# Set-up of the Pool engine's constant tables and the semaphore waits between Pool and the vector engine ahead of the slot tables

A Trainium2 kernel in raw Bass, reviewed for correctness before it was run.

## The reference

~~~python
import numpy as np
import jax
import jax.numpy as jnp
def _softmax(x, axis=-1):
    return jax.nn.softmax(x, axis=axis)
def _gelu(x):
    return jax.nn.gelu(x, approximate=True)
def _silu(x):
    return jax.nn.silu(x)
def _sigmoid(x):
    return jax.nn.sigmoid(x)
def _layernorm(x, axis=-1, eps=1e-05):
    m = jnp.mean(x, axis=axis, keepdims=True)
    v = jnp.var(x, axis=axis, keepdims=True)
    return (x - m) / jnp.sqrt(v + eps)
def _scatter_add(tgt, idx, src, axis=0):
    return tgt.at[idx].add(src)
def _segment_sum(src, seg, n):
    return jax.ops.segment_sum(src, seg, n)
kernel_name = 'mk_gnn_preln_d4_gnn_r64_beb694'
def setup_inputs(seed: int=0):
    np.random.seed(seed)
    _w = jnp.asarray
    def _rec_inputs():
        import jax
        import jax.numpy as jnp
        _gk = jax.random.key(seed)
        x = -0.0003929 + 0.9999 * jax.random.normal(jax.random.fold_in(_gk, 1), (512, 512), jnp.float32)
        src = jax.random.randint(jax.random.fold_in(_gk, 2), (8192,), 0, 512, jnp.int32)
        dst = jnp.minimum((512 * jax.random.uniform(jax.random.fold_in(_gk, 3), (8192,)) ** 2.0).astype(jnp.int32), 32767)
        _o = jnp.argsort(dst, stable=True)
        src = src[_o]
        dst = dst[_o]
        edge_attr_8 = -4.48278e-06 + 1.00019 * jax.random.normal(jax.random.fold_in(_gk, 12), (8192, 8), jnp.float32)
        return (x, src, dst, edge_attr_8)
    x, src, dst, edge_attr_8 = _rec_inputs()
    def _L0_gnn_setup():
        import jax, jax.numpy as jnp
        import numpy as np
        L, C, H, E = (512, 512, 8, 16384)
        D = C // H
        HID = 1024
        EPS = 1e-05
        def _ln(x, g, b):
            mu = jnp.mean(x, axis=-1, keepdims=True)
            var = jnp.var(x, axis=-1, keepdims=True)
            return (x - mu) * jax.lax.rsqrt(var + EPS) * g + b
        def _sparse_attention(z, row, col, bias, Wq, bq, Wk, bk, Wv, bv, Wo, bo):
            q = (z @ Wq + bq).reshape(L, H, D)
            k = (z @ Wk + bk).reshape(L, H, D)
            v = (z @ Wv + bv).reshape(L, H, D)
            scale = 1.0 / jnp.sqrt(jnp.asarray(D, z.dtype))
            scores = jnp.einsum('ehd,ehd->eh', q[row], k[col]) * scale + bias
            m = jax.ops.segment_max(scores, row, num_segments=L)
            p = jnp.exp(scores - m[row])
            ssum = jax.ops.segment_sum(p, row, num_segments=L)
            alpha = p / ssum[row]
            out = jax.ops.segment_sum(alpha[:, :, None] * v[col], row, num_segments=L)
            return out.reshape(L, C) @ Wo + bo
        key = jax.random.key(seed)
        ks = jax.random.split(key, 12)
        s = 0.02
        inp = {'x': jax.random.normal(ks[0], (L, C), jnp.float32), 'row_index': jnp.sort(jax.random.randint(ks[1], (E,), 0, L)), 'col_index': jax.random.randint(ks[2], (E,), 0, L), 'att_bias': jax.random.normal(ks[3], (E, H), jnp.float32), 'Wq': jax.random.normal(ks[4], (C, C), jnp.float32) * s, 'bq': jnp.zeros((C,), jnp.float32), 'Wk': jax.random.normal(ks[5], (C, C), jnp.float32) * s, 'bk': jnp.zeros((C,), jnp.float32), 'Wv': jax.random.normal(ks[6], (C, C), jnp.float32) * s, 'bv': jnp.zeros((C,), jnp.float32), 'Wo': jax.random.normal(ks[7], (C, C), jnp.float32) * s, 'bo': jnp.zeros((C,), jnp.float32), 'ln1_g': jnp.ones((C,), jnp.float32), 'ln1_b': jnp.zeros((C,), jnp.float32), 'ln2_g': jnp.ones((C,), jnp.float32), 'ln2_b': jnp.zeros((C,), jnp.float32), 'W1': jax.random.normal(ks[8], (C, HID), jnp.float32) * s, 'b1': jnp.zeros((HID,), jnp.float32), 'W2': jax.random.normal(ks[9], (HID, C), jnp.float32) * s, 'b2': jnp.zeros((C,), jnp.float32)}
        return inp
    _L0_gnn_all = _L0_gnn_setup()
    _L0_gnn_in = {k: v for k, v in _L0_gnn_all.items() if k in ('Wq', 'bq', 'Wk', 'bk', 'Wv', 'bv', 'Wo', 'bo', 'ln1_g', 'ln1_b', 'ln2_g', 'ln2_b', 'W1', 'b1', 'W2', 'b2')}
    del _L0_gnn_all
    def _L1_gnn_setup():
        import jax, jax.numpy as jnp
        import numpy as np
        N, E, D = (50000, 6250, 512)
        EPS = 1e-05
        key = jax.random.key(seed)
        ks = jax.random.split(key, 5)
        scale = 1.0 / np.sqrt(D)
        x = jax.random.normal(ks[0], (N, D), dtype=jnp.float32)
        edge_index = jax.random.randint(ks[1], (2, E), 0, N, dtype=jnp.int32)
        W_l = jax.random.normal(ks[2], (D, D), dtype=jnp.float32) * scale
        b_l = jnp.zeros((D,), dtype=jnp.float32)
        W_r = jax.random.normal(ks[3], (D, D), dtype=jnp.float32) * scale
        gamma = jnp.ones((D,), dtype=jnp.float32)
        beta = jnp.zeros((D,), dtype=jnp.float32)
        return {'x': x, 'edge_index': edge_index, 'W_l': W_l, 'b_l': b_l, 'W_r': W_r, 'gamma': gamma, 'beta': beta}
    _L1_gnn_all = _L1_gnn_setup()
    _L1_gnn_in = {k: v for k, v in _L1_gnn_all.items() if k in ('W_l', 'b_l', 'W_r', 'gamma', 'beta')}
    del _L1_gnn_all
    def _L2_gnn_setup():
        import jax, jax.numpy as jnp
        import numpy as np
        N_NODES = 10000
        def gcn_conv(x, edge_index, W, b):
            n = x.shape[0]
            loop = jnp.arange(n)
            src = jnp.concatenate([edge_index[0], loop])
            dst = jnp.concatenate([edge_index[1], loop])
            deg = jax.ops.segment_sum(jnp.ones_like(dst, dtype=x.dtype), dst, num_segments=n)
            dinv = jnp.where(deg > 0, jax.lax.rsqrt(deg), 0.0)
            norm = dinv[src] * dinv[dst]
            h = x @ W
            msg = h[src] * norm[:, None]
            out = jax.ops.segment_sum(msg, dst, num_segments=n)
            return out + b
        key = jax.random.key(seed)
        k1, k2, k3, k4 = jax.random.split(key, 4)
        c = [512, 1024, 512]
        x = jax.random.normal(k1, (N_NODES, c[0]), dtype=jnp.float32)
        edge_index = jax.random.randint(k2, (2, 2500), 0, N_NODES, dtype=jnp.int64)
        W1 = jax.random.normal(k3, (c[0], c[1]), dtype=jnp.float32) / np.sqrt(c[0])
        b1 = jnp.zeros((c[1],), dtype=jnp.float32)
        W2 = jax.random.normal(k4, (c[1], c[2]), dtype=jnp.float32) / np.sqrt(c[1])
        b2 = jnp.zeros((c[2],), dtype=jnp.float32)
        return {'x': x, 'edge_index': edge_index, 'W1': W1, 'b1': b1, 'W2': W2, 'b2': b2}
    _L2_gnn_all = _L2_gnn_setup()
    _L2_gnn_in = {k: v for k, v in _L2_gnn_all.items() if k in ('W1', 'b1', 'W2', 'b2')}
    del _L2_gnn_all
    def _L3_gnn_setup():
        import jax, jax.numpy as jnp
        import numpy as np
        N, D, E = (50000, 512, 6250)
        LN_EPS = 1e-05
        key = jax.random.key(seed)
        ks = jax.random.split(key, 8)
        x = jax.random.normal(ks[0], (N, D), dtype=jnp.float32)
        edge_index = jax.random.randint(ks[1], (2, E), 0, N, dtype=jnp.int64)
        s = 1.0 / np.sqrt(D)
        W1 = jax.random.uniform(ks[2], (D, D), jnp.float32, -s, s)
        b1 = jax.random.uniform(ks[3], (D,), jnp.float32, -s, s)
        W2 = jax.random.uniform(ks[4], (D, D), jnp.float32, -s, s)
        b2 = jax.random.uniform(ks[5], (D,), jnp.float32, -s, s)
        eps = jnp.zeros((), dtype=jnp.float32)
        gamma = jnp.ones((D,), dtype=jnp.float32)
        beta = jnp.zeros((D,), dtype=jnp.float32)
        return {'x': x, 'edge_index': edge_index, 'eps': eps, 'W1': W1, 'b1': b1, 'W2': W2, 'b2': b2, 'gamma': gamma, 'beta': beta}
    _L3_gnn_all = _L3_gnn_setup()
    _L3_gnn_in = {k: v for k, v in _L3_gnn_all.items() if k in ('eps', 'W1', 'b1', 'W2', 'b2', 'gamma', 'beta')}
    del _L3_gnn_all
    return {'x': x, 'src': src, 'dst': dst, 'edge_attr_8': edge_attr_8, 'L0_gnn_Wq': _L0_gnn_in['Wq'], 'L0_gnn_bq': _L0_gnn_in['bq'], 'L0_gnn_Wk': _L0_gnn_in['Wk'], 'L0_gnn_bk': _L0_gnn_in['bk'], 'L0_gnn_Wv': _L0_gnn_in['Wv'], 'L0_gnn_bv': _L0_gnn_in['bv'], 'L0_gnn_Wo': _L0_gnn_in['Wo'], 'L0_gnn_bo': _L0_gnn_in['bo'], 'L0_gnn_ln1_g': _L0_gnn_in['ln1_g'], 'L0_gnn_ln1_b': _L0_gnn_in['ln1_b'], 'L0_gnn_ln2_g': _L0_gnn_in['ln2_g'], 'L0_gnn_ln2_b': _L0_gnn_in['ln2_b'], 'L0_gnn_W1': _L0_gnn_in['W1'], 'L0_gnn_b1': _L0_gnn_in['b1'], 'L0_gnn_W2': _L0_gnn_in['W2'], 'L0_gnn_b2': _L0_gnn_in['b2'], 'L1_gnn_W_l': _L1_gnn_in['W_l'], 'L1_gnn_b_l': _L1_gnn_in['b_l'], 'L1_gnn_W_r': _L1_gnn_in['W_r'], 'L1_gnn_gamma': _L1_gnn_in['gamma'], 'L1_gnn_beta': _L1_gnn_in['beta'], 'L2_gnn_W1': _L2_gnn_in['W1'], 'L2_gnn_b1': _L2_gnn_in['b1'], 'L2_gnn_W2': _L2_gnn_in['W2'], 'L2_gnn_b2': _L2_gnn_in['b2'], 'L3_gnn_eps': _L3_gnn_in['eps'], 'L3_gnn_W1': _L3_gnn_in['W1'], 'L3_gnn_b1': _L3_gnn_in['b1'], 'L3_gnn_W2': _L3_gnn_in['W2'], 'L3_gnn_b2': _L3_gnn_in['b2'], 'L3_gnn_gamma': _L3_gnn_in['gamma'], 'L3_gnn_beta': _L3_gnn_in['beta']}
def reference(x, src, dst, edge_attr_8, L0_gnn_Wq, L0_gnn_bq, L0_gnn_Wk, L0_gnn_bk, L0_gnn_Wv, L0_gnn_bv, L0_gnn_Wo, L0_gnn_bo, L0_gnn_ln1_g, L0_gnn_ln1_b, L0_gnn_ln2_g, L0_gnn_ln2_b, L0_gnn_W1, L0_gnn_b1, L0_gnn_W2, L0_gnn_b2, L1_gnn_W_l, L1_gnn_b_l, L1_gnn_W_r, L1_gnn_gamma, L1_gnn_beta, L2_gnn_W1, L2_gnn_b1, L2_gnn_W2, L2_gnn_b2, L3_gnn_eps, L3_gnn_W1, L3_gnn_b1, L3_gnn_W2, L3_gnn_b2, L3_gnn_gamma, L3_gnn_beta):
    import jax
    import jax.numpy as jnp
    def _L0_gnn_ref(x, att_bias, Wq, bq, Wk, bk, Wv, bv, Wo, bo, ln1_g, ln1_b, ln2_g, ln2_b, W1, b1, W2, b2, row_index, col_index):
        import jax, jax.numpy as jnp
        import numpy as np
        L, C, H, E = (512, 512, 8, 16384)
        D = C // H
        HID = 1024
        EPS = 1e-05
        def _ln(x, g, b):
            mu = jnp.mean(x, axis=-1, keepdims=True)
            var = jnp.var(x, axis=-1, keepdims=True)
            return (x - mu) * jax.lax.rsqrt(var + EPS) * g + b
        def _sparse_attention(z, row, col, bias, Wq, bq, Wk, bk, Wv, bv, Wo, bo):
            q = (z @ Wq + bq).reshape(L, H, D)
            k = (z @ Wk + bk).reshape(L, H, D)
            v = (z @ Wv + bv).reshape(L, H, D)
            scale = 1.0 / jnp.sqrt(jnp.asarray(D, z.dtype))
            scores = jnp.einsum('ehd,ehd->eh', q[row], k[col]) * scale + bias
            m = jax.ops.segment_max(scores, row, num_segments=L)
            p = jnp.exp(scores - m[row])
            ssum = jax.ops.segment_sum(p, row, num_segments=L)
            alpha = p / ssum[row]
            out = jax.ops.segment_sum(alpha[:, :, None] * v[col], row, num_segments=L)
            return out.reshape(L, C) @ Wo + bo
        z = _ln(x, ln1_g, ln1_b)
        att = _sparse_attention(z, row_index, col_index, att_bias, Wq, bq, Wk, bk, Wv, bv, Wo, bo)
        x = x + att
        z = _ln(x, ln2_g, ln2_b)
        ff = jax.nn.silu(z @ W1 + b1) @ W2 + b2
        return x + ff
    def _L1_gnn_ref(x, edge_index, W_l, b_l, W_r, gamma, beta):
        import jax, jax.numpy as jnp
        import numpy as np
        N, E, D = (50000, 6250, 512)
        EPS = 1e-05
        n = x.shape[0]
        src, dst = (edge_index[0], edge_index[1])
        agg = jax.ops.segment_sum(x[src], dst, num_segments=n)
        cnt = jax.ops.segment_sum(jnp.ones((src.shape[0],), x.dtype), dst, num_segments=n)
        mean_agg = agg / jnp.maximum(cnt, 1.0)[:, None]
        h = mean_agg @ W_l.T + b_l + x @ W_r.T
        mu = jnp.mean(h, axis=0)
        var = jnp.var(h, axis=0)
        h = (h - mu) * jax.lax.rsqrt(var + EPS) * gamma + beta
        return jax.nn.relu(h) + x
    def _L2_gnn_ref(x, edge_index, W1, b1, W2, b2):
        import jax, jax.numpy as jnp
        import numpy as np
        N_NODES = 10000
        def gcn_conv(x, edge_index, W, b):
            n = x.shape[0]
            loop = jnp.arange(n)
            src = jnp.concatenate([edge_index[0], loop])
            dst = jnp.concatenate([edge_index[1], loop])
            deg = jax.ops.segment_sum(jnp.ones_like(dst, dtype=x.dtype), dst, num_segments=n)
            dinv = jnp.where(deg > 0, jax.lax.rsqrt(deg), 0.0)
            norm = dinv[src] * dinv[dst]
            h = x @ W
            msg = h[src] * norm[:, None]
            out = jax.ops.segment_sum(msg, dst, num_segments=n)
            return out + b
        h = jax.nn.relu(gcn_conv(x, edge_index, W1, b1))
        h = jax.nn.relu(gcn_conv(h, edge_index, W2, b2))
        return h
    def _L3_gnn_ref(x, edge_index, eps, W1, b1, W2, b2, gamma, beta):
        import jax, jax.numpy as jnp
        import numpy as np
        N, D, E = (50000, 512, 6250)
        LN_EPS = 1e-05
        i, j = (edge_index[0], edge_index[1])
        agg = jax.ops.segment_sum(x[j], i, num_segments=x.shape[0])
        h = (1.0 + eps) * x + agg
        h = jax.nn.relu(h @ W1.T + b1)
        h = h @ W2.T + b2
        mu = jnp.mean(h, axis=-1, keepdims=True)
        var = jnp.var(h, axis=-1, keepdims=True)
        out = (h - mu) * jax.lax.rsqrt(var + LN_EPS) * gamma + beta
        return out
    edge_index = jnp.stack([src, dst])
    h = jnp.maximum(_layernorm(x, axis=-1), 0.0)
    x = x + _L0_gnn_ref(h, edge_attr_8, L0_gnn_Wq, L0_gnn_bq, L0_gnn_Wk, L0_gnn_bk, L0_gnn_Wv, L0_gnn_bv, L0_gnn_Wo, L0_gnn_bo, L0_gnn_ln1_g, L0_gnn_ln1_b, L0_gnn_ln2_g, L0_gnn_ln2_b, L0_gnn_W1, L0_gnn_b1, L0_gnn_W2, L0_gnn_b2, src, dst)
    h = jnp.maximum(_layernorm(x, axis=-1), 0.0)
    x = x + _L1_gnn_ref(h, edge_index, L1_gnn_W_l, L1_gnn_b_l, L1_gnn_W_r, L1_gnn_gamma, L1_gnn_beta)
    h = jnp.maximum(_layernorm(x, axis=-1), 0.0)
    x = x + _L2_gnn_ref(h, edge_index, L2_gnn_W1, L2_gnn_b1, L2_gnn_W2, L2_gnn_b2)
    h = jnp.maximum(_layernorm(x, axis=-1), 0.0)
    x = x + _L3_gnn_ref(h, edge_index, L3_gnn_eps, L3_gnn_W1, L3_gnn_b1, L3_gnn_W2, L3_gnn_b2, L3_gnn_gamma, L3_gnn_beta)
    return x
_drawn_inputs = setup_inputs
def setup_inputs(seed=0):
    import zlib
    import numpy as np
    out = dict(_drawn_inputs(seed))
    spreads = {'L0_gnn_bq': (0.0, 0.8),
     'L0_gnn_bk': (0.0, 2.0),
     'L0_gnn_bv': (0.0, 0.307),
     'L0_gnn_bo': (0.0, 0.1),
     'L0_gnn_ln1_g': (1.0, 0.6),
     'L0_gnn_ln1_b': (0.0, 0.758),
     'L0_gnn_ln2_g': (1.0, 0.6),
     'L0_gnn_ln2_b': (0.0, 0.8),
     'L0_gnn_b1': (0.0, 0.429),
     'L0_gnn_b2': (0.0, 0.1),
     'L1_gnn_b_l': (0.0, 2.0),
     'L1_gnn_gamma': (1.0, 0.2),
     'L1_gnn_beta': (0.0, 0.292),
     'L2_gnn_b1': (0.0, 0.39),
     'L2_gnn_b2': (0.0, 0.306),
     'L3_gnn_gamma': (1.0, 0.2),
     'L3_gnn_beta': (0.0, 0.1)}
    factors = {'L0_gnn_Wq': 7.602,
     'L0_gnn_Wk': 7.372,
     'L3_gnn_b1': 24.412,
     'L3_gnn_b2': 8.0,
     'edge_attr_8': 2.878}
    for name, (base, spread) in spreads.items():
        noise = np.random.default_rng([zlib.crc32(name.encode()), seed]).standard_normal(out[name].shape)
        drawn = base * np.exp(spread * noise) if base else spread * noise
        out[name] = jnp.asarray(drawn.astype(out[name].dtype))
    for name, factor in factors.items():
        out[name] = (out[name] * factor).astype(out[name].dtype)
    return out
~~~

## The kernel before

This version passed the check below.

Parts that the change does not touch are left out, as marked.

~~~python
from collections import namedtuple
from contextlib import ExitStack
import concourse.bass as bass
from concourse import mybir
ALU = mybir.AluOpType
ACT = mybir.ActivationFunctionType
AX = mybir.AxisListType
F32 = mybir.dt.float32
F32R = mybir.dt.float32r
BF16 = mybir.dt.bfloat16
F16 = mybir.dt.float16
I32 = mybir.dt.int32
U16 = mybir.dt.uint16
P = 128
N = 512
D = 512
F = 1024
H = 8
DH = D // H
E = 8192
NT = N // P
FT = F // P
ET = E // P
BW = 14
NBK = -(-N // BW)
KW = H + 1
BROWS = BW * KW
BLOCKS = P // BW
TAKEN = BLOCKS * BW
LEFT = P - TAKEN
assert NT * TAKEN + NT * LEFT == N and LEFT * NT <= BW and NBK == NT * BLOCKS + 1
SLOTS = 100
GROUP = 4
NG = SLOTS // GROUP
RING = 2
ACC = 4
STAGES = 3
FIXED = SLOTS - GROUP
MAX_TRIPS = -(-(ET * NBK - FIXED) // GROUP)
FLOOR = -3e38
ENDS, PICK, NEEDS = 130, 200, 400
LN_EPS = 1e-5
NO_EDGE = -1e30
HIGHEST = 3e38
UNITS = NT * H // 2
HELD = 8
W_SHIFT = 60.0
TINY = 1e-37
COLS = {}
# ... lines 50 to 52 left out
N_COLS = sum(t for _, t in COLS.values())
ROWS = ("bv", "bo", "b2_0", "b2_2", "b2_3", "gamma3", "beta3")
Place = namedtuple("Place", ("full", "rounded"))
def gnn_kernel(nc, x, src, dst, bias, eps, cols, rows, wq, wk, wv, wo, w1_0, w2_0,
               wl_t, wr_t, w1_2, w2_2, w1_3t, w2_3t, out):
    ctx = ExitStack()
    with ctx:
        def sb(name, shape, dt=F32):
            return ctx.enter_context(nc.sbuf_tensor(name, shape, dt))
# ... lines 62 to 65 left out
        def sem(name):
            return ctx.enter_context(nc.semaphore(name))
# ... lines 68 to 167 left out
        LAST_BANKS = (3, 0, 1, 2)
# ... lines 169 to 186 left out
        acc = ctx.enter_context(nc.psum_tensor("acc", [P, ACC * N], F32))
        bank = [acc[:, i * N:(i + 1) * N] for i in range(ACC)]
        bank += [ctx.enter_context(nc.psum_tensor(f"bank{i}", [P, N], F32)) for i in range(ACC, 8)]
        S = {name: sem(name) for name in (
            "x_in0", "x_in1", "x_in2", "x_in3", "src_in", "dst_in", "bias_in", "cols_in", "rows_in", "eps_in",
            "wq_in", "wk_in", "wv_in",
            "wo_in", "w1_0_in", "w1_0_hi", "w1_0_lo", "w2_0_in", "w2_0_hi", "w2_0_lo", "w_lr_in", "w_lr_hi",
            "w_lr_lo", "w1_2_in", "w1_2_hi", "w1_2_lo", "w2_2_in", "w2_2_hi", "w2_2_lo", "w_3_in", "w_3_hi",
            "w_3_lo", "hi_scalar", "lo_vector", "wo_hi", "wo_lo", "base_ready",
            "rcnt_ready", "dinv_ready", "c1_parts_ready", "loops_added", "c2_hi_ready", "mean_ready",
            "out_done", "vector_order", "scalar_order", "pool_order", "consts", "tables",
            "eps_column", "ln_var", "ln_std", "ln_coef", "h_ready", "z_ready",
            "bias_top", "bias_turned", "bias_column", "bias_spread", "bias_low", "lows_mm", "lows_ready", "weights_exp", "turned", "t_ready",
            "x_sums", "z_scalar", "meets_ready", "ranks_mm", "ranks_ready", "ends_mm", "ends_ready", "rounds_ready", "slots_ready", "slots_mm",
            "picks_ready", "rows_ready", "picks_mm", "weights_mm", "weights_read", "round_steps", "built", "pair_mm", "pair_steps",
            "evacuated", "staged", "b_out0", "b_out1", "b_out2", "c2_in", "qkv_mm",
            "qkv_ready",
            "c1_ready", "no_edge_ready", "bv_in", "b_ready", "qk_steps", "st_mm", "lows_found", "e_ready", "e_turned",
            "p_ready", "pv_mm", "x_again", "att_ready", "wo_mm", "ff1_mm",
            "ff1_ready", "ff2_mm", "deg_mm", "deg_diag", "deg_parts", "deg_std", "third_added", "loop_steps", "c2_turned", "c2_ready",
            "agg1_mm", "lin1_mm", "bn_var", "bn_std", "bn_coef", "bn_ready", "back_mm", "y_ready",
            "agg2_mm", "agg2_ready", "gcn1_mm", "gcn1_ready", "gcn2_mm", "gcn2_ready", "agg2b_mm", "agg3_mm",
            "agg3_ready", "gin1_mm", "gin1_ready", "gin2_mm", "b2_rows", "out_ready")}
        parts, made = {}, {"hi_scalar": 0, "lo_vector": 0}
        for name, tiles in (("att", NT), ("ff_in", NT), ("ff_mid", FT), ("h1", NT), ("h1_t", NT), ("mean", NT), ("y", NT),
                            ("gcn_in", NT), ("gcn_mid", FT), ("gcn_out", NT), ("h3", NT), ("gin_in", NT),
                            ("gin_mid", NT)):
            hi_by, lo_by = "scalar", "vector"
            hi_by, lo_by = "hi_" + hi_by, "lo_" + lo_by
            parts[name] = (hi_by, made[hi_by], lo_by, made[lo_by])
            made[hi_by] += tiles
            made[lo_by] += tiles
        qkv_group = [g for g, steps in enumerate([7, 4, 3] + [2] * 13 + [0, 2, 0, 2, 0, 2, 0] + [2]) for _ in range(steps)]
        Z_BANKS = (3, 0, 4, 5)
        LAST_V = range(3 * NT - 2, 3 * NT)
        assert qkv_group[NT * LAST_V[0] - 1] + RING < NG - 1
        chunk_w = bank[4][:, 0:H * GROUP]
        def block_parts(n):
            b = NBK - 1 - n
            if b == NBK - 1:
                return [((t, slice(TAKEN, P)), t * LEFT, LEFT) for t in range(NT)]
            first = b % BLOCKS
            return [((b // BLOCKS, slice(first, first + (BW - 1) * BLOCKS + 1, BLOCKS)), 0, BW)]
        def blocks_out(k, b):
            return 16 * sum(len(block_parts(i)) for i in range(k, b, STAGES))
        block = ctx.enter_context(nc.Block())
        @block.sync
        def _(sp):
            for t in range(NT):
                sp.dma_start(x_sb[:, t, :], x[t * P:(t + 1) * P, :]).then_inc(S[f"x_in{t}"], 16)
            sp.dma_start(wslot[:, 0, :, :], k_major(wq)).then_inc(S["wq_in"], 16)
            sp.dma_start(wslot[:, 1, :, :], k_major(wk)).then_inc(S["wk_in"], 16)
            sp.dma_start(wslot[:, 2, :, :], k_major(wv)).then_inc(S["wv_in"], 16)
            sp.dma_start(row_bc[:, 0, :], rows[0:1, :].partition_broadcast(P)).then_inc(S["bv_in"], 16)
            for b in range(NBK):
                sp.wait_ge(S["staged"], b + 1)
                for (t, nodes), first, n in block_parts(b):
                    sp.dma_start(by_head[nodes, t, :, :],
                                 stage[first * KW:(first + n) * KW, b % STAGES, :]
                                 ).then_inc(S[f"b_out{b % STAGES}"], 16)
            for k in range(STAGES):
                sp.wait_ge(S[f"b_out{k}"], blocks_out(k, NBK))
            sp.sem_inc(S["b_ready"], 1)
            sp.wait_ge(S["weights_read"], 2)
            sp.dma_start(wslot[:, 3, :, :], k_major(wo)).then_inc(S["wo_in"], 16)
            for n in range(1, len(ROWS)):
                sp.dma_start(row_bc[:, n, :], rows[n:n + 1, :].partition_broadcast(P)
                             ).then_inc(S["rows_in"], 16)
            sp.wait_ge(S["st_mm"], UNITS)
            sp.dma_start(c2, counts).then_inc(S["c2_in"], 16)
            for t in range(NT):
                sp.dma_start(x_sb[:, t, :], x[t * P:(t + 1) * P, :]).then_inc(S["x_again"], 16)
            sp.wait_ge(S["c2_in"], 16)
            sp.wait_ge(S["pv_mm"], 2 * NT)
            def load(name, matrix, half=None):
                to = weights[name][0].full
                if half is not None:
                    to = to[:, half * NT:(half + 1) * NT, :]
                elif matrix.shape[1] == F:
                    to = to.rearrange("p (k a) n -> p k (a n)", a=2)
                sp.dma_start(to, k_major(matrix)).then_inc(S[name + "_in"], 16)
            load("w1_0", w1_0)
            load("w2_0", w2_0)
            sp.wait_ge(S["ff1_mm"], FT)
            load("w_lr", wl_t, 0)
            load("w_lr", wr_t, 1)
            sp.wait_ge(S["ff2_mm"], NT)
            load("w1_2", w1_2)
            sp.wait_ge(S["lin1_mm"], NT)
            load("w2_2", w2_2)
            sp.wait_ge(S["gcn1_mm"], FT)
            load("w_3", w1_3t, 0)
            load("w_3", w2_3t, 1)
            for t in range(NT):
                sp.wait_ge(S["out_ready"], t + 1)
                sp.dma_start(out[t * P:(t + 1) * P, :], z_sb[:, t, :]).then_inc(S["out_done"], 16)
            sp.wait_ge(S["out_done"], 16 * NT)
        @block.gpsimd
        def _(pool):
            nc.gpsimd.iota(steps[:, :], [[1, 1 + SLOTS]], base=0, channel_multiplier=0,
                           allow_small_or_imprecise_dtypes=True).then_inc(S["tables"], 1)
            nc.gpsimd.memset(ident[:, :], 0.0).then_inc(S["pool_order"], 1)
            nc.gpsimd.memset(ones[:, :], 1.0).then_inc(S["pool_order"], 1)
            pool.wait_ge(S["pool_order"], 2)
            nc.gpsimd.affine_select(out=ident[:, :], in_=ident[:, :], compare_op=ALU.not_equal, fill=1.0,
                                    base=0, pattern=[[-1, P]], channel_multiplier=1).then_inc(S["consts"], 1)
            nc.gpsimd.affine_select(out=before[:, :], in_=ones[:, :], compare_op=ALU.is_gt, fill=0.0,
                                    base=0, pattern=[[1, P]], channel_multiplier=-1).then_inc(S["consts"], 1)
            nc.gpsimd.iota(low_f, [[-BW, NBK + 1]], base=(NBK - 1) * BW, channel_multiplier=0,
                           allow_small_or_imprecise_dtypes=True).then_inc(S["tables"], 2)
            nc.gpsimd.iota(need_c[:, :], [[0, 1]], base=-NBK, channel_multiplier=1,
                           allow_small_or_imprecise_dtypes=True).then_inc(S["tables"], 1)
            nc.gpsimd.memset(wp[:, :, 0, H:].bitcast(F32), 1.0).then_inc(S["tables"], 1)
            nc.gpsimd.memset(wp[:, :, 1, H:].bitcast(F32), 0.0).then_inc(S["tables"], 1)
            node_of = iota_f[:, :].rearrange("p (t c) -> p t c", t=NT)
            for t in range(NT):
                nc.gpsimd.iota(node_of[:, t, 0:TAKEN].rearrange("p (i j) -> p i j", j=BLOCKS),
                               [[1, BW], [BW, BLOCKS]], base=t * TAKEN, channel_multiplier=0,
                               allow_small_or_imprecise_dtypes=True).then_inc(S["tables"], 1)
            nc.gpsimd.iota(node_of[:, :, TAKEN:], [[LEFT, NT], [1, LEFT]], base=NT * TAKEN, channel_multiplier=0,
                           allow_small_or_imprecise_dtypes=True).then_inc(S["tables"], 1)
        @block.scalar
        def _(act):
            act.dma_start(idx_dst, dst.rearrange("(t p) -> t p", p=P)).then_inc(S["dst_in"], 16)
            act.dma_start(att_b, bias).then_inc(S["bias_in"], 16)
            act.dma_start(idx_src, src.rearrange("(t p) -> t p", p=P)).then_inc(S["src_in"], 16)
            act.dma_start(col[:, :], cols).then_inc(S["cols_in"], 16)
            act.dma_start(gin_c[:, :], eps.rearrange("(a b) -> a b", a=1).partition_broadcast(P)
                          ).then_inc(S["eps_in"], 16)
            def ln_std(n, t):
                act.wait_ge(S["ln_var"], n * NT + t + 1)
                nc.scalar.activation(std[:, t:t + 1], mv[:, t, 1:2], ACT.Sqrt, bias=eps_c[:, 0:1]
                                     ).then_inc(S["ln_std"], 1)
            def twice(name, t, whole, hi, source, function, done, between=None, **kw):
                nc.scalar.activation(hi.rounded[:, t, :], source, function, **kw).then_inc(S[parts[name][0]], 1)
                if between:
                    between()
                nc.scalar.activation(whole.full[:, t, :], source, function, **kw).then_inc(S[done], 1)
            def ln_relu_parts(n, name, whole, hi, done, ahead=False):
                for t in range(NT):
                    if t == 0 or not ahead:
                        ln_std(n, t)
                    act.wait_ge(S["ln_coef"], n * NT + t + 1)
                    twice(name, t, whole, hi, x_sb[:, t, :], ACT.Relu, done,
                          between=(lambda: ln_std(n, t + 1)) if ahead and t < NT - 1 else None,
                          bias=shift[:, t:t + 1], scale=rstd[:, t:t + 1])
            def ln_relu(n, to, done):
                for t in range(NT):
                    ln_std(n, t)
                    act.wait_ge(S["ln_coef"], n * NT + t + 1)
                    nc.scalar.activation(to[:, t, :], x_sb[:, t, :], ACT.Relu, bias=shift[:, t:t + 1],
                                         scale=rstd[:, t:t + 1]).then_inc(S[done], 1)
            def weight_hi(name, q):
                part = slice(q * FT // 4, (q + 1) * FT // 4)
                lo, hi = weights[name]
                nc.scalar.copy(hi.rounded[:, part, :], lo.full[:, part, :]).then_inc(S[name + "_hi"], 1)
            def to_t(done, banks, to=t_sb, gain=None, offset=None):
                for t in range(NT):
                    act.wait_ge(S["turned"], done + t + 1)
                    kw = {}
                    if gain:
                        kw = dict(bias=colp(offset, t), scale=colp(gain, t))
                    nc.scalar.activation(to[:, t, :], bank[banks + t][:, :], ACT.Identity, **kw
                                         ).then_inc(S["t_ready"], 1)
            act.wait_ge(S["eps_column"], 1)
            act.sem_inc(S["evacuated"], 2)
            def ln_stds(n):
                act.wait_ge(S["ln_var"], n * NT + NT)
                nc.scalar.activation(std[:, :], mv[:, :, 1], ACT.Sqrt, bias=eps_c[:, 0:1]).then_inc(S["ln_std"], NT)
            nc.scalar.activation(std[:, 0:1], eps_c[:, :], ACT.Exp).then_inc(S["scalar_order"], 1)
            for t in range(2):
                act.wait_ge(S[f"x_in{t}"], 16)
                nc.scalar.activation(h_sb[:, t, :], x_sb[:, t, :], ACT.Identity, accum_out=x_sums[:, t:t + 1]
                                     ).then_inc(S["x_sums"], 1)
            act.wait_ge(S["x_sums"], 2)
            nc.scalar.activation(x_means[:, :], x_sums[:, :], ACT.Copy, scale=-1.0 / D).then_inc(S["x_sums"], 1)
            act.wait_ge(S["x_sums"], 3)
            for t in range(2):
                nc.scalar.activation(h_sb[:, t, :], x_sb[:, t, :], ACT.Square, bias=x_means[:, t:t + 1],
                                     accum_out=x_squares[:, t:t + 1]).then_inc(S["x_sums"], 1)
            nc.scalar.activation(mv[:, 0:2, 0], x_means[:, :], ACT.Copy, scale=-1.0).then_inc(S["ln_var"], 1)
            act.wait_ge(S["x_sums"], 5)
            nc.scalar.activation(mv[:, 0:2, 1], x_squares[:, :], ACT.Copy, scale=1.0 / D).then_inc(S["ln_var"], 1)
            act.wait_ge(S["bias_low"], 1)
            for h in range(H):
                nc.scalar.activation(att_b[:, h, :], att_b[:, h, :], ACT.Exp, bias=bmax_all[0:ET, h:h + 1]
                                     ).then_inc(S["weights_exp"], 1)
            act.wait_ge(S["scalar_order"], 1)
            nc.scalar.activation(std[:, 0:1], eps_c[:, :], ACT.Sqrt).then_inc(S["scalar_order"], 1)
            act.wait_ge(S["scalar_order"], 2)
            ln_stds(0)
            act.wait_ge(S["ln_coef"], NT)
            for t in range(NT):
                nc.scalar.activation(h_sb[:, t, :], x_sb[:, t, :], ACT.Relu, bias=shift[:, t:t + 1],
                                     scale=rstd[:, t:t + 1]).then_inc(S["h_ready"], 1)
            ln_stds(1)
            act.wait_ge(S["ln_coef"], 2 * NT)
            for t in (2, 3):
                nc.scalar.activation(z_sb[:, t, :], h_sb[:, t, :], ACT.Identity, bias=shift[:, t:t + 1],
                                     scale=rstd[:, t:t + 1]).then_inc(S["z_scalar"], 1)
            act.wait_ge(S["cols_in"], 16)
            def z_turned(t):
                act.wait_ge(S["turned"], t + 1)
                nc.scalar.activation(t_sb[:, t, :], bank[Z_BANKS[t]][:, :], ACT.Identity, bias=colp("ln1_b", t),
                                     scale=colp("ln1_g", t)).then_inc(S["t_ready"], 1)
            def clear(b):
                nc.scalar.copy(bank[b][0:BROWS, :], zero_c[0:BROWS, :].broadcast_to([BROWS, N])
                               ).then_inc(S["evacuated"], 1)
            z_turned(0)
            z_turned(1)
            act.wait_ge(S["t_ready"], 2)
            clear(Z_BANKS[0])
            z_turned(2)
            z_turned(3)
            clear(Z_BANKS[1])
            act.wait_ge(S["ends_ready"], 1)
            for b in range(NBK):
                if b % 8 == 0:
                    _, pairs_end = nc.values_load_multi_w_load_instructions(
                        ends_u[0:1, b:min(b + 8, NBK + 3)], engines=[mybir.EngineType.Activation])
                a = bank[(b + 1) % ACC][0:BROWS, :]
                act.wait_ge(S["pair_mm"], pairs_end[b % 8])
                if b >= STAGES:
                    act.wait_ge(S[f"b_out{b % STAGES}"], blocks_out(b % STAGES, b))
                nc.scalar.copy(stage[0:BROWS, b % STAGES, :], a).then_inc(S["staged"], 1)
# ... lines 412 to 516 left out
        def _(dve):
# ... lines 518 to 575 left out
            mark(nc.vector.memset(ends_u[:, :], 0.0))
            dve.wait_ge(S["tables"], 3)
            mark(nc.vector.tensor_copy(slot1[:, :], steps[0:ET, 1:1 + SLOTS]))
            mark(nc.vector.tensor_single_scalar(high_f, low_f[:, 0:NBK], float(BW - 1), ALU.add))
            dve.wait_ge(S["dst_in"], 16)
            link(nc.vector.tensor_copy(dst_f, idx_dst))
            mark(nc.vector.tensor_reduce(tops[:, 0:1], dst_f, AX.X, ALU.max))
            link(nc.vector.tensor_reduce(tops[:, 1:2], dst_f, AX.X, ALU.min))
            link(nc.vector.tensor_scalar(meets_lo, low_f[:, 0:NBK], tops[:, 0:1], None, ALU.is_le))
            nc.vector.scalar_tensor_tensor(out=meets, in0=high_f, scalar=tops[:, 1:2], in1=meets_lo,
                                           op0=ALU.is_ge, op1=ALU.mult).then_inc(S["meets_ready"], 1)
            dve.wait_ge(S["consts"], 2)
            nc.vector.tensor_tensor(upto, before[0:ET, 0:ET], ident[0:ET, 0:ET], ALU.add
                                    ).then_inc(S["meets_ready"], 1)
            mark(nc.vector.tensor_copy(ident_b[:, :], ident[:, :]))
            dve.wait_ge(S["lows_mm"], 1)
            nc.vector.tensor_scalar(low_b, bank[5][0:NBK, 0:P], -1.0, 1.0, ALU.mult, ALU.add).then_inc(S["lows_ready"], 1)
            def x_moments(t):
                dve.wait_ge(S[f"x_in{t}"], 16)
                moments(t, x_sb, "ln_var")
            def ln_coefs(n):
                dve.wait_ge(S["ln_std"], n * NT + NT)
                link(nc.vector.reciprocal(rstd[:, :], std[:, :]))
                nc.vector.scalar_tensor_tensor(out=shift[:, :], in0=mv[:, :, 0], scalar=-1.0, in1=rstd[:, :],
                                               op0=ALU.mult, op1=ALU.mult).then_inc(S["ln_coef"], NT)
            dve.wait_ge(S["ranks_mm"], 1)
            nc.vector.tensor_copy(ranks, bank[4][0:NBK, 0:2 * ET + 1]).then_inc(S["ranks_ready"], 1)
            dve.wait_ge(S["bias_in"], 16)
            nc.vector.tensor_reduce(bmax[0:ET, :], att_b, AX.X, ALU.max).then_inc(S["bias_top"], 1)
            dve.wait_ge(S["src_in"], 16)
            mark(nc.vector.tensor_copy(src_f, idx_src))
            dve.wait_ge(S["ends_mm"], 1)
            mark(nc.vector.tensor_copy(ends[:, :], bank[4][0:NBK, ENDS:ENDS + 2]))
            mark(nc.vector.tensor_copy(ends_row[:, 0:NBK], bank[4][0:1, ENDS + 2:ENDS + 2 + NBK]))
            dve.wait_ge(S["ranks_ready"], 1)
            settle()
            mark(nc.vector.scalar_tensor_tensor(out=order_f, in0=ranks[:, 0:ET], scalar=ends[:, 0:1],
                                                in1=ranks[:, ET:2 * ET], op0=ALU.add, op1=ALU.mult))
            def step(count, ins, wait=True):
                ins.then_inc(S["round_steps"], 1)
                if wait:
                    dve.wait_ge(S["round_steps"], count)
            def slot_table(r, base, c):
                step(base + 1, nc.vector.tensor_scalar(inside[:, c], slot1[0:NBK, c], ends[:, 0:1], None, ALU.is_gt))
                nc.vector.scalar_tensor_tensor(out=slot_hot[:, c], in0=slot1[0:NBK, c], scalar=ends[:, 1:2],
                                               in1=inside[:, c], op0=ALU.is_le, op1=ALU.mult
                                               ).then_inc(S["slots_ready"], 1)
            def slot_picks(r, base, c):
                def column(first):
                    return slice(first + c.start, first + c.stop)
                dve.wait_ge(S["slots_mm"], r + 1)
                nc.vector.tensor_tensor(pick[:, c], bank[4][0:ET, column(PICK)], slot1[:, c], ALU.is_equal
                                        ).then_inc(S["picks_ready"], 1)
                nc.vector.tensor_single_scalar(rows_u[:, c], bank[4][0:1, column(NEEDS)], float(NBK + 1),
                                               ALU.add).then_inc(S["rows_ready"], 1)
            def slot_masks(c):
                n = c.stop - c.start
                return nc.vector.tensor_tensor(
                    mask[:, c, :, :], steps[:, 1:1 + BW].unsqueeze(1).unsqueeze(1).broadcast_to([P, n, 2, BW]),
                    picked[:, 1, c].unsqueeze(2).unsqueeze(3).broadcast_to([P, n, 2, BW]), ALU.is_equal)
            def slot_weights(count, c):
                for q in range(2):
                    from_pe = bank[6 + q][:, 0:4 * SLOTS].rearrange("p (h s) -> p s h", h=4)[:, c, :]
                    step(count + 1 + q, nc.vector.tensor_copy(wp[:, c, 0, 4 * q:4 * q + 4], from_pe), q == 1)
                for q in range(2):
                    from_pe = bank[6 + q][:, 0:4 * SLOTS].rearrange("p (h s) -> p s h", h=4)[:, c, :]
                    step(count + 3 + q, nc.vector.tensor_tensor(wp[:, c, 1, 4 * q:4 * q + 4], from_pe,
                                                                wp[:, c, 0, 4 * q:4 * q + 4].bitcast(F32),
                                                                ALU.subtract), q == 1)
            def chunk_weights(count):
                from_pe = chunk_w.rearrange("p (h s) -> p s h", h=H)
                step(count + 1, nc.vector.tensor_copy(wp[:, chunk, 0, 0:H], from_pe))
                step(count + 2, nc.vector.tensor_tensor(wp[:, chunk, 1, 0:H], from_pe,
                                                        wp[:, chunk, 0, 0:H].bitcast(F32), ALU.subtract))
            whole, early = slice(0, SLOTS), slice(0, RING * GROUP)
            later, chunk = slice(RING * GROUP, SLOTS), slice(FIXED, SLOTS)
            next_masks, last_masks = slice(RING * GROUP, 6 * GROUP), slice(6 * GROUP, SLOTS)
            def slot_columns(r, base, c, first):
                dve.wait_ge(S["picks_mm"], r + 1)
                step(base + 2, nc.vector.tensor_copy(
                    picked[:, :, c], bank[5][:, 0:2 * SLOTS].rearrange("p (a s) -> p a s", a=2)[:, :, c]))
                step(base + 3, slot_masks(first), False)
            def one_hots(u, s0, ks=range(GROUP), freed=None):
                for k in ks:
                    if freed is not None:
                        dve.wait_ge(S["pair_mm"], freed + (k + 2))
                    nc.vector.tensor_scalar(hot_ring[:, u, k, :], iota_f[:, :], picked[:, 0, s0 + k:s0 + k + 1], None,
                                            ALU.is_equal)
            def left_sides(u, s0):
                c = slice(s0, s0 + GROUP)
                nc.vector.tensor_tensor(
                    st_ring[:, u, :, :, :],
                    mask[:, c, :, :].rearrange("p s a w -> p (s a) w").unsqueeze(3).broadcast_to(
                        [P, 2 * GROUP, BW, KW]),
                    wp[:, c, :, :].bitcast(F32).rearrange("p s a k -> p (s a) k").unsqueeze(2).broadcast_to(
                        [P, 2 * GROUP, BW, KW]), ALU.mult).then_inc(S["built"], 1)
            def build(g, u, s0, freed=None):
                one_hots(u, s0, freed=freed)
                left_sides(u, s0)
            def qkv_out(n):
                t = n % NT
                dve.wait_ge(S["qkv_mm"], n + 1)
                if n < 2 * NT:
                    b = colp("bq" if n < NT else "bk", t)
                    hi, lo = (q_hi, q_lo) if n < NT else (k_hi, k_lo)
                    nc.vector.tensor_scalar(hi[:, t, :], bank[4 + t][:, :], b, None, ALU.add).then_inc(S["qk_steps"], 1)
                    dve.wait_ge(S["qk_steps"], n + 1)
                    ins = nc.vector.scalar_tensor_tensor(out=lo[:, t, :], in0=bank[4 + t][:, :], scalar=b,
                                                         in1=hi[:, t, :].bitcast(F32), op0=ALU.add,
                                                         op1=ALU.subtract)
                else:
                    ins = nc.vector.tensor_tensor(v_sb[:, t, :, 0:DH],
                                                  bank[4 + t][:, :].rearrange("p (h d) -> p h d", h=H),
                                                  rowp("bv").rearrange("p (h d) -> p h d", h=H), ALU.add)
                ins.then_inc(S["qkv_ready"], 1)
            settle()
            dve.wait_ge(S["tables"], 7 + NT)
            slot_table(0, 0, whole)
            dve.wait_ge(S["bias_turned"], 1)
            nc.vector.tensor_reduce(top_c[:, :], bank[6][0:H, 0:ET], AX.X, ALU.max).then_inc(S["bias_column"], 1)
            x_moments(2)
            slot_picks(0, 0, whole)
            dve.wait_ge(S["bias_spread"], 1)
            nc.vector.tensor_scalar(bmax_all[0:ET, :], bank[6][0:ET, ET:ET + H], -1.0, W_SHIFT, ALU.mult, ALU.add
                                    ).then_inc(S["bias_low"], 1)
            x_moments(3)
            slot_columns(0, 0, whole, early)
            one_hots(0, 0)
            ln_coefs(0)
            for t in range(NT):
                dve.wait_ge(S["h_ready"], t + 1)
                moments(t, h_sb, "ln_var")
            dve.wait_ge(S["weights_mm"], 1)
            slot_weights(3, early)
            ln_coefs(1)
            for t in (0, 1):
                ln_plain(1, t, h_sb)
            left_sides(0, 0)
            slot_weights(7, later)
            dve.sem_inc(S["weights_read"], 1)
            build(1, 1, GROUP)
            step(12, slot_masks(next_masks))
            link(nc.vector.tensor_scalar(rounds_f[:, :], ends_row[:, NBK - 1:NBK], float(GROUP - 1 - FIXED),
                                         float(GROUP), ALU.add, ALU.max))
            link(nc.vector.tensor_copy(pairs_i[:, :], rounds_f[:, :]))
            mark(nc.vector.tensor_single_scalar(rounds_i[:, :], pairs_i[:, :], GROUP.bit_length() - 1,
                                                ALU.logical_shift_right))
            nc.vector.tensor_single_scalar(ends_u[:, 0:NBK], ends_row[:, 0:NBK], 1.0, ALU.add
                                           ).then_inc(S["ends_ready"], 1)
            dve.wait_ge(S["cols_in"], 16)
            dve.wait_ge(S["bv_in"], 16)
            settle()
            dve.wait_ge(S["ends_ready"], 1)
            trips = dve.value_load(rounds_i[0:1, 0:1], min_val=1, max_val=MAX_TRIPS)
            for g in range(RING, NG - 1):
                build(g, g % RING, g * GROUP, (g - RING) * GROUP)
                if g == RING + 1:
                    step(13, slot_masks(last_masks))
                for n in range(LAST_V[0]):
                    if qkv_group[(n + 1) * NT - 1] + RING == g:
                        qkv_out(n)
            settle()
            with nc.vector.Fori(0, trips) as j:
                build(NG - 1, 0, FIXED, j * GROUP + (FIXED - RING * GROUP))
                at = j * 6 + 13
                dve.wait_ge(S["built"], j + NG)
                step(at + 1, nc.vector.tensor_single_scalar(slot1[:, chunk], slot1[:, chunk], float(GROUP), ALU.add))
                slot_table(j + 1, at + 1, chunk)
                slot_picks(j + 1, at + 1, chunk)
                slot_columns(j + 1, at + 1, chunk, chunk)
                dve.wait_ge(S["weights_mm"], j + 2)
                chunk_weights(at + 4)
            dve.sem_inc(S["weights_read"], 1)
            for n in LAST_V:
                qkv_out(n)
            def edges_out(m):
                source = bank[4][:, :] if m == 0 else c1[:, m, :]
                dve.wait_ge(*((S["c2_turned"], 1) if m == 0 else (S["c1_ready"], 2 if m == 1 else m + 1)))
                nc.vector.tensor_scalar(no_edge[:, m, :], source, 0.0, NO_EDGE, ALU.is_equal, ALU.mult
                                        ).then_inc(S["no_edge_ready"], 1)
            def lowest(n):
                m = n // 4
                dve.wait_ge(S["st_mm"], n + 1)
                dve.wait_ge(S["no_edge_ready"], m + 1)
                for a in range(2):
                    i, h = 2 * n + a, 2 * (n % 4) + a
                    if i >= HELD:
                        dve.wait_ge(S["e_turned"], i - HELD + 1)
                    nc.vector.tensor_tensor_reduce(
                        out=held_e[:, i % HELD, :], in0=bank[2 * (n % 2) + a][:, :], in1=no_edge[:, m, :],
                        scale=-DH ** -0.5, scalar=HIGHEST, op0=ALU.add, op1=ALU.min,
                        accum_out=low_col[:, m, h:h + 1]).then_inc(S["lows_found"], 1)
            def weigh(n):
                m = n // 4
                for a in range(2):
                    h = 2 * (n % 4) + a
                    dve.wait_ge(S["e_turned"], 2 * n + a + 1)
                    p = by_head[:, :, h, m * P:(m + 1) * P]
                    nc.vector.tensor_tensor(p, bank[4 + a][:, :].rearrange("p (t j) -> p t j", t=NT), p, ALU.mult
                                            ).then_inc(S["p_ready"], 1)
            def normalise(j):
                m, half = j // 2, j % 2
                dve.wait_ge(S["pv_mm"], j + 1)
                o = bank[6 + half][:, 0:NT * (DH + 1)].rearrange("p (h d) -> p h d", h=NT)
                link(nc.vector.tensor_single_scalar(rsum[:, half, :], o[:, :, DH], TINY, ALU.max))
                link(nc.vector.reciprocal(rsum[:, half, :], rsum[:, half, :]))
                nc.vector.tensor_tensor(z_sb[:, m, half * (D // 2):(half + 1) * (D // 2)].rearrange(
                                            "p (h d) -> p h d", h=NT), o[:, :, 0:DH],
                                        rsum[:, half, :].unsqueeze(2).broadcast_to([P, NT, DH]), ALU.mult
                                        ).then_inc(S["att_ready"], 1)
            def on_diagonal(to, column):
                nc.vector.tensor_tensor(to.rearrange("p (t c) -> p t c", t=NT),
                                        ident[:, :].unsqueeze(1).broadcast_to([P, NT, P]),
                                        column[:, :].unsqueeze(2).broadcast_to([P, NT, P]), ALU.mult
                                        ).then_inc(S["deg_diag"], 1)
            def wo_lo(t):
                dve.wait_ge(S["wo_hi"], t + 1)
                nc.vector.tensor_tensor(t_lo.rounded[:, t, :], t_lo.full[:, t, :],
                                        c1_hi.rounded[:, t, :].bitcast(F32), ALU.subtract).then_inc(S["wo_lo"], 1)
            edges_out(0)
            lowest(0)
            for n in range(UNITS):
                if n + 1 < UNITS:
                    lowest(n + 1)
                weigh(n)
                if n < 3:
                    edges_out(n + 1)
# ... lines 803 to 1024 left out
        def _(pe):
# ... lines 1026 to 1191 left out
            bias_turned()
            pe.wait_ge(S["tables"], 6)
            pe.wait_ge(S["lows_ready"], 1)
            pair_table(0, slice(0, SLOTS))
            zeros((1, 2)).then_inc(S["pair_mm"], 1)
# ... lines 1197 to 1373 left out
def kernel(**inputs):
# ... lines 1375 to 1398 left out
    for name, a in arrays.items():
        a = np.ascontiguousarray(a)
        feeds["in_" + name] = a
        args.append(nc.dram_tensor("in_" + name, a.shape, mybir.dt.from_np(a.dtype), kind="ExternalInput").ap())
    args.append(nc.dram_tensor("out_x", (N, D), F32, kind="ExternalOutput").ap())
# ... lines 1404 to 1407 left out
~~~

## The change

The Pool engine builds the kernel's constant tables: step numbers, block lower bounds, the ones and zeros columns of `wp`, and the node numbers in `iota_f`. The change holds back the node-number iotas until the vector engine has produced `low_b`, so the tables needed first are not followed at once by more Pool work. The vector engine no longer stops for the whole set of tables before its first `slot_table`. It goes straight on, and the later handshakes with the tensor engine pace it.

~~~diff
--- before.py
+++ after.py
@@ -297,8 +297,9 @@
             nc.gpsimd.iota(need_c[:, :], [[0, 1]], base=-NBK, channel_multiplier=1,
                            allow_small_or_imprecise_dtypes=True).then_inc(S["tables"], 1)
             nc.gpsimd.memset(wp[:, :, 0, H:].bitcast(F32), 1.0).then_inc(S["tables"], 1)
             nc.gpsimd.memset(wp[:, :, 1, H:].bitcast(F32), 0.0).then_inc(S["tables"], 1)
+            pool.wait_ge(S["lows_ready"], 1)
             node_of = iota_f[:, :].rearrange("p (t c) -> p t c", t=NT)
             for t in range(NT):
                 nc.gpsimd.iota(node_of[:, t, 0:TAKEN].rearrange("p (i j) -> p i j", j=BLOCKS),
                                [[1, BW], [BW, BLOCKS]], base=t * TAKEN, channel_multiplier=0,
@@ -688,9 +689,8 @@
                                                   bank[4 + t][:, :].rearrange("p (h d) -> p h d", h=H),
                                                   rowp("bv").rearrange("p (h d) -> p h d", h=H), ALU.add)
                 ins.then_inc(S["qkv_ready"], 1)
             settle()
-            dve.wait_ge(S["tables"], 7 + NT)
             slot_table(0, 0, whole)
             dve.wait_ge(S["bias_turned"], 1)
             nc.vector.tensor_reduce(top_c[:, :], bank[6][0:H, 0:ET], AX.X, ALU.max).then_inc(S["bias_column"], 1)
             x_moments(2)
~~~

## The check

The check is the build for the chip, then a run in the instruction-level simulator with its race detector on. The run must end, and the outputs must be finite and agree with the reference within bounds. The ways it can end:

A. it passes
B. a data race: two accesses to the same memory (SBUF, PSUM or DRAM) that nothing orders, a PSUM bank conflict among them
C. a semaphore race: a wait that different increments can meet, or an increment or clear that is not ordered with a wait and can change what the wait sees
D. deadlock or hang: instructions wait on each other for ever, whether the build finds the cycle, the simulator stops, or the run times out
E. NaN or inf turns up in an output or on the way
F. wrong values: finite, but they differ from the reference by more than the check allows
G. a read of memory that was never written or still holds another tile's data, or an access out of bounds
H. the build refuses the kernel: no space, an operand or instruction that the hardware rules do not allow, or a check of the builder such as low-precision accumulation
I. the chip stops the program with an error

## The review, before the run

**Counts on `tables`.** Only Pool increments it, in program order.
- `steps` takes it to 1, `low_f` to 3, `need_c` to 4, and the two `wp` memsets to 5 and 6.
- The four `node_of` iotas take it to 10, and the tail iota `node_of[:, :, TAKEN:]` takes it to 11.
- The removed `dve.wait_ge(S["tables"], 7 + NT)` was a wait for 11, so it covered every table.
- The waits still shown are `dve.wait_ge(S["tables"], 3)` and `pe.wait_ge(S["tables"], 6)`. Neither reaches 7 to 11.

**`iota_f`, least trusted.** Pool writes it in the five iotas after the new `pool.wait_ge(S["lows_ready"], 1)`. The vector engine reads it in `one_hots`: `nc.vector.tensor_scalar(hot_ring[:, u, k, :], iota_f[:, :], picked[:, 0, ...], None, ALU.is_equal)`. The first such read is `one_hots(0, 0)`, and every `build` repeats it.

The path from write to read has to pass through a semaphore that Pool raises after those iotas. Pool's block ends with them, and they raise only `tables`, to 7 through 11. From the removed wait to `one_hots(0, 0)` the vector engine waits on `bias_turned`, `x_in2`, `slots_mm`, `bias_spread`, `x_in3`, `picks_mm` and its own step counters.

The waits on the tensor engine bring in at most what that engine knew. Before `pair_table(0, ...)` that is `tables` at 6 and `lows_ready`, which ends at the `wp` memsets. The new Pool wait points the other way: it orders `low_b` before the iotas, not the iotas before any vector read. The write and the read therefore have no order. An unseen wait for 11 on the tensor engine would repair this, but the visible wait for 6 just before `pair_table` argues against an earlier one.

**What the run would show.** After `lows_ready` Pool has five short iotas to do. Before `one_hots(0, 0)` the vector engine must pass `ranks_mm`, `ends_mm`, `bias_turned`, `slots_mm`, `bias_spread` and `picks_mm`, with reductions and two moment passes between them. The iotas very likely land first in simulated time, so values would be right and no NaN would be read. That is luck of timing. The Trainium skill's "Trainium Architecture — The Big Picture" says engines run in parallel and synchronise only through semaphores. The race detector should flag the unordered pair.

**`wp` ones and zeros.** `left_sides(0, 0)` reads column `H`, which the memsets write. The removed wait covered this too, but the tensor engine's wait for 6 precedes `pair_table`, and the vector engine later waits on `slots_mm`. This stays ordered.

**`steps`, `low_f`, `slot1`.** The wait for 3 covers the first two, and `slot1` is made on the vector engine. Safe.

**`need_c`.** It is in place at 4, and the tensor engine waits for 6. Safe.

**`ident`, `before`.** `dve.wait_ge(S["consts"], 2)` still stands. Safe.

**Deadlock.** Pool now waits for `lows_ready`, which the vector engine raises after `lows_mm`. The inputs visible for that stage are `meets` and `upto`, which the vector engine makes before it waits for `lows_mm`, and the constants, which Pool issues before its new wait. `tables` reaches 6 before Pool stops, so the tensor engine's wait can be met. No visible wait on that path needs 7 or more, so there is no cycle.

**Semaphore races.** `lows_ready` has one visible increment and one more waiter. `tables` has a single in-order source. The `round_steps` numbering in `slot_table`, `slot_columns` and `slot_weights` is unchanged, so the waits inside `Fori` keep their values.

**Build, shapes, numerics.** No operand, shape, dtype or allocation changes. The iotas write the same values to the same places.

A: 6%. B: 86%. C: 2%. D: 2%. E: 1%. F: 1%. G: 2%. H: 0%. I: 0%.
Forecast: B.

## The result

The version failed with a data race.

~~~text
RaceCondition: Single-core race (core 0)
READ(iota_f) without proper synchronization with prior op WRITE(iota_f) which is Pool instruction #15, but this READ is only synchronized with Pool instructions through #14.
Prior Instruction I-204 :  PL Iota wait:S[lows_ready]>=1 out=[dt.float32@iota_f_set:[[512, 128], [1, 126]]] pattern=[[1, 14], [14, 9]] base=0 channel_multiplier=0  update:S[tables]++1
Current Instruction I-906 : DVE TensorScalarPtr out=[dt.float32r@wide_rounded_57_set:[[4096, 128], [1, 512]]] in=[dt.float32@iota_f_set:[[512, 128], [1, 512]], dt.float32@picked_set:[[200, 128], [1, 1]]] op0=AluOpType.is_equal reverse0=False op1=AluOpType.bypass reverse1=False apply_transpose=False is_tensor_scalar_addr=False is_scalar_tensor_tensor=False is_tensor_tensor_scan=False negate_second_output=False 
~~~

## The repair

A later version passed the same check. Against the failing version:

~~~diff
--- before.py
+++ after.py
@@ -694,18 +694,19 @@
             dve.wait_ge(S["bias_turned"], 1)
             nc.vector.tensor_reduce(top_c[:, :], bank[6][0:H, 0:ET], AX.X, ALU.max).then_inc(S["bias_column"], 1)
             x_moments(2)
             slot_picks(0, 0, whole)
             dve.wait_ge(S["bias_spread"], 1)
             nc.vector.tensor_scalar(bmax_all[0:ET, :], bank[6][0:ET, ET:ET + H], -1.0, W_SHIFT, ALU.mult, ALU.add
                                     ).then_inc(S["bias_low"], 1)
             x_moments(3)
             slot_columns(0, 0, whole, early)
+            dve.wait_ge(S["tables"], 7 + NT)
             one_hots(0, 0)
             ln_coefs(0)
             for t in range(NT):
                 dve.wait_ge(S["h_ready"], t + 1)
                 moments(t, h_sb, "ln_var")
             dve.wait_ge(S["weights_mm"], 1)
             slot_weights(3, early)
             ln_coefs(1)
             for t in (0, 1):
~~~

## Why

**The fault.** The change deletes `dve.wait_ge(S["tables"], 7 + NT)` from the vector engine. With `NT` = 4 that is a wait for 11. Pool raises `tables` to 1 after `steps`, 3 after `low_f`, 4 after `need_c`, 6 after the two `wp` memsets, 10 after the four `node_of` iotas and 11 after the tail iota. Only a wait for 11 covers all of `iota_f`, and the deleted line was the only one printed.

**How the message comes about.** The write in the message is `PL Iota wait:S[lows_ready]>=1`, with `pattern=[[1, 14], [14, 9]] base=0`. `BW` is 14, `BLOCKS` is 128 // 14 = 9 and `TAKEN` is 126, so `base=t * TAKEN` is 0 only at `t` = 0. This is the first of the four `node_of` iotas, the one that carries the new Pool wait.

The read compares `iota_f` with one column of `picked` under `is_equal` and writes 512 columns of a buffer with a row of 4096, which is `RING` × `GROUP` × `N` = 2 × 4 × 512. That is the instruction in `one_hots`. The first call in the printed code order is `one_hots(0, 0)`. The message prints no offset, so it does not say which `k` was running.

The read is ordered "only ... through #14", one Pool instruction short of the write. In code order, the instruction just before that iota is the second `wp` memset, which takes `tables` to 6. This fits `pe.wait_ge(S["tables"], 6)`. On this reading the tensor engine learns of Pool up to the memsets, and the vector engine inherits that knowledge through waits such as `slots_mm` and `picks_mm`, whose increments are in lines left out. No printed line passes on the iotas that follow.

**The added Pool wait.** `pool.wait_ge(S["lows_ready"], 1)` orders an earlier vector instruction before the iotas. It gives no order from the iotas to a later vector read. It can only make the write later. The repair leaves it in place and passes, so it does not cause the fault by itself. Whether the deletion alone would be reported without it was not run, but no printed line would order the read then either.

**The repair.** One line is added: `dve.wait_ge(S["tables"], 7 + NT)`, directly before `one_hots(0, 0)`. The diff has no other line. It is a true cure. `tables` reaches 11 only once Pool, its sole printed source, has completed the last iota, and every printed read of `iota_f` on the vector engine, in `one_hots(0, 0)` and in each `build`, comes later in that engine's program.

It adds no cycle. The vector engine raises `lows_ready` much earlier in its own program than it now waits for 11, so Pool's wait is already met from that side. The lower position also keeps the slot-table work ahead of the wait. That work uses `slot1`, `ends`, `steps` and PSUM banks, with `steps` covered by the earlier wait for 3.

**What is not settled.** The failing run gives no values, so it is not known whether the first one-hots would have been right under the simulator's timing. No measurement shows what either wait does to the run time.

## On a chip

It could do harm there: the Trainium skill's "Trainium Architecture — The Big Picture" says that engines run in parallel, are ordered only through semaphores, and that unsynchronised access to the same memory is a real hazard. A vector read that came before Pool's iotas would compare `picked` with old contents of `iota_f` and could build wrong one-hot rows. How likely that is, given the vector engine's many earlier waits, nothing shown settles.

## The review in hindsight

The forecast of B was right, and for the right pair of accesses. The deciding step was to list the `tables` values table by table and see that the remaining printed waits, for 3 and for 6, stop short of 7 to 11. The review then asked what the tensor engine could pass on and found that it ended at the `wp` memsets, which fits the message's "through #14".

It also saw that the new Pool wait points the wrong way to replace the deleted one, and it named `one_hots(0, 0)` as the first unprotected read.

Its remark that the iotas "very likely land first in simulated time" remains unproved, since the failing run shows the race and no values. Its passage on `wp` fits the message: the reported read was synchronised with Pool through #14, which in code order is the second `wp` memset, and `left_sides(0, 0)` comes later on the vector engine. The pass of the repaired version does not test this, since its wait for 11 covers `wp` too.

## What to carry to other kernels

When a wait on a counting semaphore is removed or moved, list which buffer each count stands for, and check that some remaining wait on the reader's path reaches the count of every buffer read afterwards. Knowledge inherited through another engine goes only as far as what that engine had itself waited for, directly or through others, before it raised its semaphore: here a wait for 6 says nothing about counts 7 to 11. A new wait on the producer orders earlier work before the write and does not order the write before its readers. When a wait is moved down, check every instruction that it now comes after, and every engine that relied on it through a later semaphore; the repair here put the wait directly before the first printed read of `iota_f`.
